# A change to a kernel

A Trainium2 kernel in Tile for eight cores. Each change is traced through the code before it is run; then its result is given, and at the end why.

## The inputs

From the reference program:

~~~python
kernel_name = 'mk_adaln_d2_jaxref_r8_30acf8'
~~~

The reference program's inputs, by name, type and shape, before any split over the cores:

~~~text
L0_attn_x: bfloat16 [4, 512, 256]
L0_attn_Wq: bfloat16 [256, 256]
L0_attn_Wk: bfloat16 [256, 256]
L0_attn_Wv: bfloat16 [256, 256]
L0_attn_Wo: bfloat16 [256, 256]
L0_attn_bo: bfloat16 [256]
L0_ffn_w_gate: bfloat16 [1024, 256]
L0_ffn_w_up: bfloat16 [1024, 256]
L0_ffn_w_down: bfloat16 [256, 1024]
L0_c: bfloat16 [4, 256]
L0_wmod: bfloat16 [256, 1536]
L1_attn_Wq: bfloat16 [1024, 256]
L1_attn_Wkv: bfloat16 [2048, 256]
L1_attn_q_scale: bfloat16 [128]
L1_attn_k_scale: bfloat16 [128]
L1_attn_Wg: bfloat16 [8, 256]
L1_attn_bg: bfloat16 [8]
L1_attn_Wo: bfloat16 [256, 1024]
L1_ffn_router_w: bfloat16 [8, 256]
L1_ffn_gate_up_proj: bfloat16 [8, 256, 1024]
L1_ffn_down_proj: bfloat16 [8, 512, 256]
L1_ffn_shared_gate_w: bfloat16 [256, 512]
L1_ffn_shared_up_w: bfloat16 [256, 512]
L1_ffn_shared_down_w: bfloat16 [512, 256]
L1_c: bfloat16 [4, 256]
L1_wmod: bfloat16 [256, 1536]
~~~

## The kernel

This version passes the check below. Parts that the changes do not touch are left out, as marked.

~~~python
from contextlib import ExitStack
import numpy as np
import ml_dtypes
from concourse import bass, mybir
from concourse.libnrt import (
    PhysicalAddress,
    get_dma_mask_from_physical,
    logical_to_physical_core_id,
)
from concourse.kernels.custom_comms.operand import DstId, remote_transfer
from concourse.kernels.custom_comms.mesh import tile_mesh_allgather_device
BF = mybir.dt.bfloat16
F32 = mybir.dt.float32
F32R = mybir.dt.float32r
HF = mybir.dt.float16
AF = mybir.ActivationFunctionType
ALU = mybir.AluOpType
AX = mybir.AxisListType
ET = mybir.EngineType
NEG = -1e30
I32 = mybir.dt.int32
GROUPS = [list(range(8))]
def input_shard_spec():
    ab = ("core_a", "core_b")
    return {
        "L0_attn_x": (ab, None, None),
        "L0_c": (ab, None),
        "L1_c": (ab, None),
        "L0_attn_Wq": (None, "hbm"),
        "L0_attn_Wk": (None, "hbm"),
        "L0_attn_Wv": (None, "hbm"),
    }
def _split3(v):
    bf = ml_dtypes.bfloat16
    v = v.astype(np.float32)
    a = v.astype(bf)
    r = v - a.astype(np.float32)
    b = r.astype(bf)
    c = (r - b.astype(np.float32)).astype(bf)
    return a, b, c
def _const_tables():
    bf = ml_dtypes.bfloat16
    i = np.arange(128)[:, None]
    j = np.arange(128)[None, :]
    wide = np.arange(256)[None, :]
    base = np.zeros((128, 896), np.float32)
    base[:, 0:128] = np.eye(128)
    base[:, 128:256] = np.where(j <= i, 0.0, NEG)
    win = np.where((wide >= i) & (wide <= i + 64), 0.0, NEG)
    base[:, 256:512] = win
    base[:, 768:896] = np.eye(128) * 0.0078125
    tab_a = np.stack([base, base])
    tab_a[0, :, 512:768] = np.where(wide >= 64, win, NEG)
    tab_a[1, :, 512:768] = win
    tab_b = np.zeros((2, 32, 1152), bf)
    pos = np.arange(512).astype(np.float32)
    for par in range(2):
# ... lines 58 to 63 left out
        tab_b[par, 24, 0:512] = 1
    return tab_a.astype(bf), tab_b
def kernel(tc, ins, outs):
    nc = tc.nc
# ... lines 68 to 77 left out
    with (
        tc.sbuf_pool(name="work", bufs=1) as S,
        tc.sbuf_pool(name="rot", bufs=2) as R,
    ):
        pools = {}
        def bank(nm, shape=(128, 512), dt=F32, tag="b"):
            return pools[tag].tile(list(shape), dt, name=nm, tag=tag)
        mid = bank
        stack = ExitStack()
        def phase(nm, **bufs):
            stack.close()
            for tag, n in bufs.items():
                pools[tag] = stack.enter_context(tc.psum_pool(name="p" + tag + nm, bufs=n))
        phase("a", b=2, t=1, o=1, f=2)
        x4 = S.tile([128, 4, 256], BF, name="x4", tag="tg2a")
# ... lines 93 to 97 left out
        c2 = S.tile([128, 2, 2], BF, name="c2")
        nc.scalar.dma_start(out=c2[:, 0, :], in_=ins["L0_c"][0, :].rearrange("(p t) -> p t", t=2))
        nc.scalar.dma_start(out=c2[:, 1, :], in_=ins["L1_c"][0, :].rearrange("(p t) -> p t", t=2))
        idall = S.tile([128, 130], F32, name="id32")
        id32 = idall[:, 0:128]
        wm0a = S.tile([128, 2, 512], BF, name="wm0a")
        wm0b = S.tile([128, 2, 1024], BF, name="wm0b", tag="tgva")
        wm1 = S.tile([128, 2, 1536], BF, name="wm1", tag="tg12a")
        def wm(L, t, m):
            if L:
                return wm1[:, t, 256 * m : 256 * m + 256]
            if m < 2:
                return wm0a[:, t, 256 * m : 256 * m + 256]
            return wm0b[:, t, 256 * m - 512 : 256 * m - 256]
        wm0 = ins["L0_wmod"][:, :].rearrange("(p t) f -> p t f", t=2)
        nc.sync.dma_start(out=wm0a[:], in_=wm0[:, :, 0:512])
        wqkv = S.tile([128, 3, 2, 128], BF, name="wqkv")
# ... lines 115 to 117 left out
        cb = S.tile([32, 1152], BF, name="cb", tag="tg3b")
        nc.sync.dma_start(out=cb[:], in_=cb_d[bass.ds(par, 1), :, :].rearrange("o p f -> p (o f)"))
        ca = S.tile([128, 896], BF, name="ca")
        nc.sync.dma_start(out=ca[:], in_=ca_d[bass.ds(par, 1), :, :].rearrange("o p f -> p (o f)"))
        nc.sync.dma_start(out=wm0b[:], in_=wm0[:, :, 512:1536])
        wo0 = S.tile([128, 2, 256], BF, name="wo0")
        nc.sync.dma_start(out=wo0[:], in_=ins["L0_attn_Wo"][:, :].rearrange("(s p) f -> p s f", s=2))
        bo = S.tile([128, 256], BF, name="bo")
        nc.sync.dma_start(out=bo[:], in_=ins["L0_attn_bo"][:].unsqueeze(0).to_broadcast([128, 256]))
        xw = S.tile([128, 3, 256], BF, name="xw")
# ... lines 128 to 132 left out
        gu_n = S.tile([128, 2, 4, 2, 256], BF, name="gu_n", tag="tg8a")
        for i, nm in enumerate(("L0_ffn_w_gate", "L0_ffn_w_up")):
            nc.sync.dma_start(out=gu_n[:, i], in_=ins[nm][:, :].rearrange("(k p t) d -> p k t d", p=128, t=2))
        wd_n = S.tile([128, 2, 1024], BF, name="wd_n", tag="tg4a")
        nc.sync.dma_start(out=wd_n[:], in_=ins["L0_ffn_w_down"][:, :].rearrange("(t p) h -> p t h", p=128))
        qkv_n = S.tile([128, 24, 256], BF, name="qkv_n", tag="tg12b")
        nc.sync.dma_start(out=qkv_n[:, 0:8], in_=ins["L1_attn_Wq"][:, :].rearrange("(h p) d -> p h d", p=128))
        nc.sync.dma_start(out=qkv_n[:, 8:24], in_=ins["L1_attn_Wkv"][:, :].rearrange("(h p) d -> p h d", p=128))
        wo_n = S.tile([128, 2, 1024], BF, name="wo_n", tag="tg4b")
        nc.sync.dma_start(out=wo_n[:], in_=ins["L1_attn_Wo"][:, :].rearrange("(t p) m -> p t m", p=128))
        rg_n = S.tile([16, 256], BF, name="rg_n")
        nc.sync.dma_start(out=rg_n[0:8, :], in_=ins["L1_attn_Wg"][:, :])
        nc.sync.dma_start(out=rg_n[8:16, :], in_=ins["L1_ffn_router_w"][:, :])
        bg = S.tile([128, 8], BF, name="bg")
        nc.sync.dma_start(out=bg[:], in_=ins["L1_attn_bg"][:].unsqueeze(0).to_broadcast([128, 8]))
        qks = S.tile([128, 2], BF, name="qks")
# ... lines 149 to 152 left out
        def load_expert(e):
            nc.sync.dma_start(
                out=egl[e // 6][:, e % 6], in_=ins["L1_ffn_gate_up_proj"][e].rearrange("(p t) f -> p t f", t=2)
            )
            nc.sync.dma_start(
                out=edl[e // 4][:, e % 4], in_=ins["L1_ffn_down_proj"][e].rearrange("(j p) f -> p j f", p=128)
            )
        egl[0] = S.tile([128, 6, 2, 1024], BF, name="egu0")
        edl[0] = S.tile([128, 4, 4, 256], BF, name="edn0")
# ... lines 162 to 167 left out
        mhalf = S.tile([128, 8], F32, name="mhalf")
        nc.vector.memset(mhalf[:], -0.5)
        mone = S.tile([128, 4], F32, name="mone")
        nc.gpsimd.memset(mone[:], -1.0)
        ones_b = S.tile([128, 128], BF, name="ones_b")
        nc.vector.memset(ones_b[:], 1.0)
        ones_r = S.tile([128, 2], F32R, name="ones_r")
        nc.vector.memset(ones_r[:].bitcast(F32), 1.0)
        modc, gat, rgat, scol = [None, None], [None, None], [None, None], [None, None]
        def silu_col(L):
            th = S.tile([128, 2], F32, name=f"th{L}")
            nc.scalar.activation(th[:], c2[:, L, :], AF.Tanh, scale=0.5)
            sc = S.tile([128, 2], F32, name=f"sc{L}")
            nc.vector.scalar_tensor_tensor(sc[:], th[:], 1.0, c2[:, L, :], ALU.add, ALU.mult)
            scb = S.tile([128, 2], HF, name=f"scb{L}")
            nc.vector.tensor_scalar(scb[:], sc[:], 0.5, None, ALU.mult)
            scol[L] = scb
        def modulation(L, m0, m1):
# ... lines 186 to 198 left out
            def evac():
                nc.vector.tensor_copy(mc[:, m0:m1].rearrange("p a b -> p (a b)"), pc[:, 0 : 2 * n])
                for m in range(m0, m1):
                    if m in (1, 4):
                        eng = nc.vector if m1 == 2 else nc.gpsimd
                        eng.tensor_scalar(mc[:, m, :], mc[:, m, :], 1.0, None, ALU.add)
                if m1 == 6 and L == 0:
                    gate_cols(L)
            return evac
        gmt = [None, None]
        def gate_cols(L):
            g = modc[L][:].rearrange("p (a b) c -> p a b c", b=3)[:, :, 2, :]
            gm = S.tile([128, 2, 2, 2], F32, name=f"gm{L}")
            gmt[L] = gm
            hi = S.tile([128, 2, 2], F32, name=f"ghi{L}")
            lo = S.tile([128, 2, 2], F32, name=f"glo{L}")
            sg = S.tile([128, 2, 2], F32, name=f"gsgn{L}")
            P = nc.gpsimd
# ... lines 217 to 225 left out
            gd = nc.dram_tensor(f"gate_rows{L}", [4, 256], F32)
# ... lines 227 to 230 left out
            gt = S.tile([128, 2, 2, 256], F32, name=f"gt{L}")
# ... lines 232 to 236 left out
        for L in range(2):
            modc[L] = S.tile([128, 6, 2], F32, name=f"mc{L}")
        def rsqrt(out, x, nm, shape):
            t1 = S.tile(shape, F32, name=nm + "t1")
            t2 = S.tile(shape, F32, name=nm + "t2")
            V = nc.vector
            steps = [
                lambda: V.tensor_scalar(out.bitcast(I32), x.bitcast(I32), -0.5, float(0x5F3759DF), ALU.mult, ALU.add)
            ]
            for _ in range(2):
                steps.append(lambda: V.scalar_tensor_tensor(t1[:], out, -0.5, out, ALU.mult, ALU.mult))
                steps.append(lambda: V.tensor_tensor(t2[:], t1[:], x, ALU.mult))
                steps.append(lambda: V.scalar_tensor_tensor(out, t2[:], 1.5, out, ALU.add, ALU.mult))
            return steps
        def layernorm_T(nm, tiles, emit, cols, pair=False, wide=False, after_stats=None, before_emit=None):
            n = len(tiles)
            st = S.tile([128, n, 6], F32, name=nm + "st")
            mv = S.tile([128, n, 2], F32, name=nm + "mv")
# ... lines 255 to 261 left out
            ve = S.tile([128, n], F32, name=nm + "ve")
            nc.vector.tensor_scalar(ve[:], mv[:, :, 1], 1e-5, None, ALU.add)
            rs = S.tile([128, n], F32, name=nm + "rs")
            nc.gpsimd.tensor_tensor(rs[:], ve[:], mhalf[:, 0:n], ALU.pow)
            nmr = S.tile([128, n], F32, name=nm + "nmr")
            nc.vector.scalar_tensor_tensor(nmr[:], mv[:, :, 0], -1.0, rs[:], ALU.mult, ALU.mult)
            total = sum(P for _, P in tiles)
            if pair:
                pts = [mid(nm + "pt", (128, 512))]
            else:
                pts = [bank(nm + "pt", tag="f" if wide else "b") for _ in range(2)]
            for i, (ap, P) in enumerate(tiles):
                xn = R.tile([128, 256], BF if pair else F32, name=nm + "xn", tag="xn", bufs=3)
# ... lines 275 to 282 left out
                dst = slice(cols[i], cols[i] + P)
                if pair:
                    nc.tensor.transpose(pts[0][:, dst], xn[0:P, :].bitcast(F32), id32[0:P, 0:P])
                else:
# ... lines 287 to 289 left out
            if before_emit:
                before_emit()
            if pair:
                pv = pts[0][:, 0:total].bitcast(BF).rearrange("p (t u) -> p t u", u=2)
                emit(0, pv[:, :, 0])
# ... lines 295 to 298 left out
        def mod_dve(out, src, mc, s_i, c_i, two):
            nc.vector.tensor_scalar(
                out, src, mc[:, c_i, two : two + 1], mc[:, s_i, two : two + 1], ALU.mult, ALU.add
            )
        def mod_act(out, src, mc, s_i, c_i, two):
            nc.scalar.activation(
                out, src, AF.Identity, bias=mc[:, s_i, two : two + 1], scale=mc[:, c_i, two : two + 1]
            )
        def mod_into(hT, mc, s_i, c_i):
            def emit(two, src):
                n = src.shape[-1]
                (mod_dve, mod_act)[two](hT[:, two, 0:n], src, mc, s_i, c_i, two)
            return emit
        hT = S.tile([128, 2, 2, 512], BF, name="hT", tag="tg_woT")
        h32 = [None, None]
        def emit_a0(two, src):
            h32[two] = R.tile([128, 512], F32, name="h32", tag="r2k", bufs=6)
            if two == 0:
                mod_dve(h32[0][:], src, modc[0], 0, 1, two)
                return
            mod_act(h32[1][:], src, modc[0], 0, 1, two)
            nc.scalar.copy(hT[:, 0, 0, :], h32[0][:])
            nc.vector.tensor_copy(hT[:, 0, 1, :], h32[1][:])
            nc.vector.tensor_tensor(hT[:, 1, 0, :], h32[0][:], hT[:, 0, 0, :], ALU.subtract)
            nc.gpsimd.tensor_tensor(hT[:, 1, 1, :], h32[1][:], hT[:, 0, 1, :], ALU.subtract)
            silu_col(1)
        wz = S.tile([128, 512], BF, name="wz")
        nc.vector.memset(wz[:], 0.0)
        def warm_pe(n, tag="b"):
            pwm = bank("pwm", tag=tag)
            for k in range(n):
                nc.tensor.matmul(pwm[:], ones_b[:], wz[:], start=True, stop=True, skip_group_check=True)
        wpad = S.tile([128, 2, 2, 8, 64], BF, name="wpad", tag="tg2c")
        nc.vector.memset(wpad[:], 0.0)
# ... lines 333 to 335 left out
        def a0_after():
            silu_col(0)
            for qk in range(2):
                for two in range(2):
                    src = wqkv[:, qk, two, :].rearrange("p (l d) -> p l d", d=16)
                    nc.scalar.activation(
                        wpad[:, qk, two, :, 0:48].rearrange("p l (r d) -> p l r d", d=16),
                        src.unsqueeze(2).to_broadcast([128, 8, 3, 16]), AF.Copy, scale=1.0 if qk else 0.25,
                    )
        def a0_before():
            modulation(0, 0, 2)()
        layernorm_T(
            "a0", [(x4[:, t, :], 128) for t in range(4)], emit_a0, [0, 128, 256, 384], wide=True,
            after_stats=a0_after, before_emit=a0_before,
        )
        QK = S.tile([128, 4, 2, 512], BF, name="QK", tag="tgQK")
        warm_pe(5)
        def proj_pair(p):
            pq = [None, None]
            for qk in (1, 0):
# ... lines 356 to 364 left out
                sel = 640 + 128 * p if qk else 512
                nc.tensor.matmul(pq[qk][:], cb[0:32, sel : sel + 128], cb[0:32, 0:512], start=False, stop=True)
            for qk in (1, 0):
                hi = R.tile([128, 512], BF, name="hi", tag="hi", bufs=2)
# ... lines 369 to 372 left out
        vhl = S.tile([128, 4, 8, 33], BF, name="vhl", tag="tgsgu")
        nc.gpsimd.memset(vhl[:, :, :, 32:33], 1.0)
        def proj_v():
            pv_ = bank("pv", (128, 4, 128), tag="f")
            for t in range(4):
                for two in range(2):
                    for hl in range(2):
                        nc.tensor.matmul(
                            pv_[:, t, :], hT[:, hl, two, 128 * t : 128 * t + 128], wqkv[:, 2, two, :],
                            start=(two == 0 and hl == 0), stop=(two == 1 and hl == 1),
                        )
            pvv = pv_[:].rearrange("p t (l d) -> p t l d", d=16)
            nc.scalar.copy(vhl[:, :, :, 0:16], pvv)
            nc.vector.tensor_tensor(vhl[:, :, :, 16:32], pvv, vhl[:, :, :, 0:16], ALU.subtract)
        fill = []
        pools["ftag"] = "f"
        def pair_T(nm, blocks, n):
            out = S.tile([128, n, 2, 128], BF, name=nm, tag="tg_" + nm)
            def group(b0):
                m = min(4, n - b0)
                pt = bank("ptw", (128, 4, 2, 128), BF, tag=pools["ftag"])
                for b in range(m):
                    src = blocks[b0 + b].rearrange("p (q u) -> p q u", u=2)
                    for two in range(2):
                        nc.tensor.transpose(pt[:, b, two, :], src[:, :, two], idb)
                copy = nc.scalar.copy
                return lambda: copy(out[:, b0 : b0 + m], pt[:, 0:m])
            for b0 in range(0, n, 4):
                fill.append(lambda b0=b0: group(b0))
            return out
        guT = pair_T("guT", [gu_n[:, i, k, t, :] for i in range(2) for k in range(4) for t in range(2)], 16)
        wdT = pair_T("wdT", [wd_n[:, t, 256 * k : 256 * k + 256] for k in range(4) for t in range(2)], 8)
        early, fill = fill, []
        qkvT = pair_T("qkvT", [qkv_n[:, h, :] for h in range(24)], 24)
        woT = S.tile([128, 8, 256], BF, name="woT", tag="tg_woT")
        def wo_fill(t):
            pt = bank("ptwo", (128, 8, 128), BF, tag=pools["ftag"])
            for h in range(8):
                nc.tensor.transpose(pt[:, h, :], wo_n[:, t, 128 * h : 128 * h + 128], idb)
            return lambda: nc.scalar.copy(woT[:, :, 128 * t : 128 * t + 128], pt[:])
        fill.append(lambda: wo_fill(0))
        fill.append(lambda: wo_fill(1))
        rgT = S.tile([128, 16, 2], BF, name="rgT")
        def rg_fill():
            prg = bank("prg", (128, 16), tag="f")
            nc.tensor.transpose(prg[:, 0:16], rg_n[:, :].bitcast(F32), id32[0:16, 0:16])
            return lambda: nc.vector.tensor_copy(rgT[:].rearrange("p a b -> p (a b)").bitcast(F32), prg[:, 0:16])
        late, g = fill, early
        fill = [lambda: modulation(0, 2, 6)] + g + [lambda: modulation(1, 0, 6), rg_fill]
        ctxp = S.tile([128, 576, 2], BF, name="ctxp")
        nc.gpsimd.memset(ctxp[:, 0:64, :], 0.0)
# ... lines 424 to 426 left out
        def stage_scores(u):
# ... lines 428 to 431 left out
            for b in range(2):
                nc.tensor.matmul(
                    ps[:, half * b : half * b + half, q0 : q0 + 128], idb,
                    causal.unsqueeze(1).to_broadcast([128, half, 128]), start=True, stop=False, skip_group_check=True,
                )
            for i in range(half):
                for b in range(2):
                    l = hl[half * b + i]
                    o = 64 * (l % 2)
                    nc.tensor.matmul(
                        ps[:, half * b + i, 0:n], QK[o : o + 64, l // 2, 0, q0 : q0 + 128], QK[o : o + 64, l // 2, 1, 0:n],
                        start=False, stop=True, tile_position=(o, 0), skip_group_check=True,
                    )
            nm = R.tile([128, 4], F32, name="nm", tag="nm", bufs=3)
            nc.vector.tensor_reduce(nm[:, 0:nh], ps[:, :, 0:n], AX.X, ALU.max, negate=True)
            st_nm[u] = nm
            st_p[u] = R.tile([128, 1024], HF, name="P", tag="r2k", bufs=6)
            return ps
        def stage_exp(u, ps):
            qt, hl = units[u]
            n = 128 * (qt + 1)
            for i in range(len(hl)):
                nc.scalar.activation(
                    st_p[u][:, n * i : n * i + n], ps[:, i, 0:n], AF.Exp, bias=st_nm[u][:, i : i + 1]
                )
        def stage_transpose(u):
            qt, hl = units[u]
            nb = (qt + 1) * len(hl)
            pt = pools["t"].tile([128, 8, 128], HF, name="pt", tag="t")
            pT = R.tile([128, 8, 128], HF, name="pTa", tag="r2k", bufs=6)
            for b in range(nb):
                nc.tensor.transpose(pt[:, b, :], st_p[u][:, 128 * b : 128 * b + 128], idh)
            nc.vector.tensor_copy(pT[:, 0:nb], pt[:, 0:nb])
            st_pt[u] = pT
        def stage_pv(u):
# ... lines 467 to 469 left out
            if first:
                st_po[qt] = pools["o"].tile([128, 8, 33], F32, name="po", tag="o")
            po = st_po[qt]
            for i, l in enumerate(hl):
                for kt in range(nk):
                    nc.tensor.matmul(
                        po[:, l, :], st_pt[u][:, i * nk + kt, :], vhl[:, kt, l, :],
                        start=(first and i == 0 and kt == 0), stop=(kt == nk - 1), skip_group_check=True,
                    )
            if 7 not in hl:
                return []
            cx = R.tile([128, 8, 16], F32, name="cx", tag="cx")
            def divide():
                ri = R.tile([128, 8], F32, name="ri", tag="ri")
                nc.vector.reciprocal(ri[:], po[:, :, 32])
                ct = R.tile([128, 8, 32], F32, name="ct", tag="ct")
                nc.vector.tensor_tensor(
                    ct[:], po[:, :, 0:32], ri[:].unsqueeze(2).to_broadcast([128, 8, 32]), ALU.mult
                )
                nc.vector.tensor_tensor(cx[:], ct[:, :, 0:16], ct[:, :, 16:32], ALU.add)
            c0 = 64 + 128 * qt
            pcx = []
            def turn():
                pcx.append(bank("pcx", (128, 128), tag="f"))
                nc.tensor.transpose(pcx[0][:], cx[:].rearrange("p a b -> p (a b)"), id32)
            def store():
                nc.scalar.copy(ctxp[:, c0 : c0 + 128, 0], pcx[0][:])
                nc.vector.tensor_tensor(
                    ctxp[:, c0 : c0 + 128, 1], pcx[0][:], ctxp[:, c0 : c0 + 128, 0], ALU.subtract
                )
            divide()
            return [turn, store]
        TT = [(0, 128, 64), (1, 128, 192), (2, 64, 0)]
        x1 = S.tile([128, 3, 256], F32, name="x1", tag="tgx1")
        tmpx = S.tile([128, 256], F32, name="tmpx", tag="tgbog")
        xb = S.tile([128, 3, 256], F32, name="xb", tag="tg3")
        def add_base(psum_ap, base_ap, P):
            nc.tensor.matmul(psum_ap, id32[0:P, 0:P], base_ap, start=True, stop=False, skip_group_check=True)
        nu = len(units)
        proj_pair(0)
# ... lines 510 to 513 left out
        for k in range(nu + 2):
# ... lines 515 to 531 left out
            if k >= 2:
                for f in [q.pop(0) for q in fin if q]:
                    f()
                fin.append(stage_pv(k - 2))
            if evac:
                evac()
# ... lines 538 to 544 left out
        for i, P, _ in TT:
            nc.tensor.matmul(
                pyx[0:P, 256 * i : 256 * i + 256], id32[0:P, 0:P], xb[0:P, i, :],
                start=(i != 1), stop=False, skip_group_check=True,
            )
        while fill:
# ... lines 551 to 554 left out
        junk = S.tile([128, 4], F32, name="junk")
        nc.scalar.activation(junk[0:64, 0:1], mhalf[0:64, 0:1], AF.Silu)
        ctxr = S.tile([128, 2, 320, 2], BF, name="ctxr")
        with tc.collective(replica_groups=GROUPS, shared_outs=[ctxr[:]], sems=1, stream="pair") as cc:
            for arm in tc.SwitchCoreId([ET.Pool]):
                me = arm.logical % 8
                base = arm.logical - me
                sp = me % 2
                transfers, taken = [], 0
                for r in (me, me ^ 1):
                    ph = logical_to_physical_core_id(base + r, arm.node_id_4, trn_type="TRN2")
                    free = get_dma_mask_from_physical(arm.pa.phys, ph) & ~taken
                    mine = [e for e in range(16) if free >> e & 1][:8]
# ... lines 568 to 570 left out
                    o = 256 * (r % 2)
                    transfers.append(
                        remote_transfer(
                            dst_ids=[DstId(rid=pa.rid, pnc=pa.pnc)],
# ... lines 575 to 583 left out
        for i, P, c0 in TT:
            py = pyx[:, 256 * i : 256 * i + 256]
            for s in range(2):
                for hl in range(2):
                    nc.tensor.matmul(
                        py[0:P, :], ctxr[:, s, c0 : c0 + P, hl], wo0[:, s, :],
                        start=False, stop=(s == 1 and hl == 1), skip_group_check=True,
                    )
        for i, P, c0 in TT:
# ... lines 593 to 600 left out
        x1g = S.tile([128, 3, 256], F32, name="x1g", tag="tg3")
# ... lines 602 to 607 left out
        sgu = S.tile([128, 2, 2, 512], BF, name="sgu", tag="tgsgu")
        nc.sync.dma_start(out=sgu[:, 0], in_=ins["L1_ffn_shared_gate_w"][:, :].rearrange("(p t) f -> p t f", t=2))
        nc.sync.dma_start(out=sgu[:, 1], in_=ins["L1_ffn_shared_up_w"][:, :].rearrange("(p t) f -> p t f", t=2))
        sdn = S.tile([128, 4, 256], BF, name="sdn", tag="tg2a")
        nc.sync.dma_start(out=sdn[:], in_=ins["L1_ffn_shared_down_w"][:, :].rearrange("(j p) f -> p j f", p=128))
        egl[1] = S.tile([128, 2, 2, 1024], BF, name="egu1", tag="tgQK")
        edl[1] = S.tile([128, 4, 4, 256], BF, name="edn1", tag="tg8a")
        for e in range(4, 8):
            load_expert(e)
        COLS = [0, 128, 256]
        h2T = S.tile([128, 2, 320], BF, name="h2T")
        def base_f0():
            for i, P, _ in TT:
                nc.tensor.matmul(
                    pyl[i][0:P, :], id32[0:P, 0:P], x1g[0:P, i, :], start=(i != 1), stop=False, skip_group_check=True
                )
        layernorm_T("f0", [(x1[0:P, i, :], P) for i, P, _ in TT], mod_into(h2T, modc[0], 3, 4), COLS, pair=True, after_stats=lambda: warm_pe(2), before_emit=base_f0)
        gT = S.tile([128, 8, 320], BF, name="gT", tag="tg5a")
        for j in range(8):
            pg_ = mid("pg_", (128, 320))
            pu_ = mid("pu_", (128, 320))
            for i, pp in enumerate((pg_, pu_)):
                for two in range(2):
# ... lines 631 to 633 left out
            si = R.tile([128, 320], BF, name="si", tag="si", bufs=2)
            nc.scalar.activation(si[:], pg_[:], AF.Silu)
            nc.vector.tensor_tensor(gT[:, j, :], pu_[:], si[:], ALU.mult)
        nc.scalar.activation(junk[:, 1:2], gT[:, 7, 0:1], AF.Exp)
        x2 = S.tile([128, 3, 256], F32, name="x2", tag="tg3b")
        for f in wo_evac:
            f()
        for i, P, _ in TT:
            py = pyl[i]
            for j in range(8):
                for t in range(2):
                    nc.tensor.matmul(
                        py[0:P, 128 * t : 128 * t + 128],
                        gT[:, j, COLS[i] : COLS[i] + P],
                        wdT[:, 2 * (j // 2) + t, j % 2, :],
                        start=False, stop=(j == 7), skip_group_check=True,
                    )
            nc.vector.tensor_tensor(x2[0:P, i, :], py[0:P, :], gat[0][0:P, 1, :], ALU.mult)
        h3T = S.tile([128, 2, 384], HF, name="h3T", tag="tg2c")
        nc.gpsimd.memset(h3T[:, :, 320:384], 0.0)
        layernorm_T("a1", [(x2[0:P, i, :], P) for i, P, _ in TT], mod_into(h3T, modc[1], 0, 1), [64, 192, 0], after_stats=lambda: warm_pe(12))
        man.enter_context(tc.manual_schedule(engines={ET.PE, ET.Activation, ET.DVE}))
        x2g = S.tile([128, 2, 256], F32, name="x2g", tag="tgx1")
        for i in range(2):
            nc.gpsimd.tensor_tensor(x2g[:, i, :], x2[:, i, :], rgat[1][:, 0, :], ALU.mult)
        qT = S.tile([128, 8, 256], HF, name="qT", tag="tg4a")
        kT = S.tile([128, 8, 384], HF, name="kT", tag="tg12a")
        sqk = S.tile([128, 1], F32, name="sqk")
        nc.gpsimd.tensor_tensor(sqk[:], qks[:, 0:1], qks[:, 1:2], ALU.mult)
        ksq = S.tile([128, 3, 8, 128], F32, name="ksq", tag="tg12b")
        nk01 = S.tile([128, 2, 8], F32, name="nk01")
        rk01 = S.tile([128, 2, 8], F32, name="rk01")
        nk2 = S.tile([128, 8], F32, name="nk2")
        rk2 = S.tile([128, 8], F32, name="rk2")
        nq = S.tile([128, 2, 8], F32, name="nq")
        rq8 = S.tile([128, 2, 8], F32, name="rq8")
        va = S.tile([128, 3, 8, 128], HF, name="va", tag="tgva")
        def project(nm, w0, kt):
            pk = [bank(nm) for _ in range(2)]
            for hb in range(2):
                for two in range(2):
                    nc.tensor.matmul(
                        pk[hb][:],
                        h3T[:, two, 128 * kt : 128 * kt + 128],
                        qkvT[:, w0 + 4 * hb : w0 + 4 + 4 * hb, two, :],
                        start=(two == 0), stop=(two == 1),
                    )
            return [x[:].rearrange("p (h d) -> p h d", d=128) for x in pk]
        pkl = {}
        def k_square(kt):
            P = 64 if kt == 2 else 128
            pkl[kt] = project("pk", 8, kt)
            for hb in range(2):
                sl = ksq[0:P, kt, 4 * hb : 4 * hb + 4]
                nc.scalar.activation(sl, pkl[kt][hb][0:P], AF.Square)
        def k_sums(kt):
            P = 64 if kt == 2 else 128
            for hb in range(2):
                sl = ksq[0:P, kt, 4 * hb : 4 * hb + 4]
                if kt < 2:
                    nc.vector.tensor_reduce(nk01[:, kt, 4 * hb : 4 * hb + 4], sl, AX.X, ALU.add)
                else:
                    nc.vector.tensor_reduce(nk2[0:P, 4 * hb : 4 * hb + 4], sl, AX.X, ALU.add)
        def k_normal(kt):
            P = 64 if kt == 2 else 128
            kn = R.tile([128, 8, 128], HF, name="kn", tag="r2k", bufs=6)
            pt = []
            def half(hb):
                r = rk01[:, kt, 4 * hb : 4 * hb + 4] if kt < 2 else rk2[0:P, 4 * hb : 4 * hb + 4]
                nc.vector.tensor_tensor(
                    kn[0:P, 4 * hb : 4 * hb + 4], pkl[kt][hb][0:P],
                    r.unsqueeze(2).to_broadcast([P, 4, 128]), ALU.mult,
                )
                if not pt:
                    pt.append(bank("ptk", (128, 8, 128), HF))
                for h in range(4 * hb, 4 * hb + 4):
                    nc.tensor.transpose(pt[0][:, h, 0:P], kn[0:P, h, :], idh[0:P, 0:P])
                if hb == 1:
                    nc.scalar.copy(kT[:, :, 128 * kt : 128 * kt + P], pt[0][:, :, 0:P])
            return [lambda: half(0), lambda: half(1)]
        def v_tile(kt):
            pv = project("pvb", 16, kt)
            for hb in range(2):
                nc.scalar.copy(va[:, kt, 4 * hb : 4 * hb + 4], pv[hb])
        pssl = []
        def q_pair(h0):
# ... lines 720 to 726 left out
            sq = R.tile([128, 2, 256], F32R, name="sq", tag="r2k", bufs=6)
            nc.scalar.activation(sq[:], pq[:], AF.Square)
            dst = qT[:, h0 : h0 + 2, :]
            if h0 >= 4:
                nc.scalar.activation(dst, pq[:], AF.Copy, scale=sqk[:, 0:1])
                return sq, None
            return sq, lambda: nc.vector.tensor_scalar(dst, pq[:], sqk[:, 0:1], None, ALU.mult)
        def q_sums(h0, sq):
            if not pssl:
                pssl.append(bank("pss", (128, 2, 8, 2)))
            for h2 in range(2):
                for i in range(2):
                    nc.tensor.matmul(
                        pssl[0][:, i, h0 + h2, :], sq[:, h2, 128 * i : 128 * i + 128], ones_r[:],
                        start=True, stop=True, skip_group_check=True,
                    )
        def interleave(a, b):
            a, b = list(a), list(b)
            while a or b:
                for z in (a, b):
                    if z:
                        z.pop(0)()
        V = nc.vector
# ... lines 750 to 754 left out
        for h0 in (0, 2):
            sq, ev = q_pair(h0)
            sqs.append(sq)
            qe.append(ev)
        V.tensor_scalar(nk01[:], nk01[:], 1e-24, None, ALU.max)
        st = rsqrt(rk01[:], nk01[:], "rk01", [128, 2, 8])
        interleave(st[:3], qe)
        q_sums(0, sqs[0])
        for h0 in (4, 6):
            sqs.append(q_pair(h0)[0])
        for f in st[3:]:
            f()
        for i in (1, 2, 3):
            q_sums(2 * i, sqs[i])
        st = [lambda: V.tensor_scalar(nq[:], pssl[0][:, :, :, 0], 1.0 / 64, 1e-24 / 64, ALU.mult, ALU.max)]
        st += rsqrt(rq8[:], nq[:], "rq8", [128, 2, 8])
        kn0 = k_normal(0) + k_normal(1)
        kn0[0]()
        kn0[1]()
        interleave(st, kn0[2:])
        gsig = S.tile([128, 2, 8], F32, name="gsig")
        def out_gates():
            pgt = mid("pgt", (128, 2, 8))
            for i in range(2):
                for two in range(2):
                    nc.tensor.matmul(
                        pgt[:, i, :], h3T[:, two, 64 + 128 * i : 192 + 128 * i], rgT[:, 0:8, two],
                        start=(two == 0), stop=(two == 1), skip_group_check=True,
                    )
            gz = S.tile([128, 2, 8], F32, name="gz")
            nc.vector.tensor_tensor(gz[:], pgt[:], bg[:].unsqueeze(1).to_broadcast([128, 2, 8]), ALU.add)
            nc.scalar.activation(gsig[:], gz[:], AF.Tanh, scale=0.5)
            nc.vector.tensor_scalar(gsig[:], gsig[:], 1.0, 0.5, ALU.add, ALU.mult)
        x3 = S.tile([128, 2, 256], F32, name="x3", tag="tg3")
        asum = S.tile([128, 2, 8], F32, name="asum")
        pa, oT, st_pt1 = [None, None], [None, None], {}
        for i in range(2):
            pa[i] = R.tile([128, 8, 256], HF, name="pa", tag="pT", bufs=2)
            nc.gpsimd.memset(pa[i][:, :, 192:256], 0.0)
        def a_scores(u):
            i, hp = divmod(u, 4)
            k0, h0 = 128 * i, 2 * hp
            ps = bank("ps1", (128, 2, 192))
            nc.tensor.matmul(
                ps[:], idb, mask1[i][:, 0:192].unsqueeze(1).to_broadcast([128, 2, 192]),
                start=True, stop=False, skip_group_check=True,
            )
            for hq in range(2):
                nc.tensor.matmul(
                    ps[:, hq, :], qT[:, h0 + hq, k0 : k0 + 128], kT[:, h0 + hq, k0 : k0 + 192],
                    start=False, stop=True, skip_group_check=True,
                )
            nm = R.tile([128, 2], F32, name="nm1", tag="nm1", bufs=3)
            nc.vector.tensor_reduce(nm[:], ps[:], AX.X, ALU.max, negate=True)
            nb = R.tile([128, 2], F32, name="nb1", tag="nb1", bufs=3)
            nc.vector.tensor_tensor(nb[:], nm[:], rq8[:, i, h0 : h0 + 2], ALU.mult)
            return ps, nb
        def a_exp(u, ps, nb):
            i, hp = divmod(u, 4)
            h0 = 2 * hp
            for hq in range(2):
                nc.scalar.activation(
                    pa[i][:, h0 + hq, 0:192], ps[:, hq, :], AF.Exp,
                    bias=nb[:, hq : hq + 1], scale=rq8[:, i, h0 + hq : h0 + hq + 1],
                    accum_out=asum[:, i, h0 + hq : h0 + hq + 1],
                )
        def a_norm(u):
            i, hp = divmod(u, 4)
            h0 = 2 * hp
            rr = R.tile([128, 2], F32, name="rr1", tag="rr1", bufs=3)
            nc.vector.reciprocal(rr[:], asum[:, i, h0 : h0 + 2])
            nc.vector.tensor_tensor(rr[:], rr[:], gsig[:, i, h0 : h0 + 2], ALU.mult)
            for hq in range(2):
                dst = pa[i][:, h0 + hq, 0:192]
                eng = nc.vector if hq or u > 5 else nc.gpsimd
                eng.tensor_scalar(dst, dst, rr[:, hq : hq + 1], None, ALU.mult)
        def a_transpose(u):
            i, hp = divmod(u, 4)
            pt = bank("pt1", (128, 2, 2, 128), HF)
            for hq in range(2):
                for ch in range(2):
                    nc.tensor.transpose(
                        pt[:, hq, ch, :], pa[i][:, 2 * hp + hq, 128 * ch : 128 * ch + 128], idh
                    )
            pT = R.tile([128, 2, 2, 128], HF, name="pT1", tag="r2k", bufs=6)
            nc.vector.tensor_copy(pT[:], pt[:])
            st_pt1[u] = pT
        pyl = []
        def a_out(u):
            i, hp = divmod(u, 4)
            for h in (2 * hp, 2 * hp + 1):
                nc.tensor.matmul(
                    pyl[i][:], oT[i][:, h, :], woT[:, h, :], start=False, stop=(h == 7), skip_group_check=True
                )
            if hp == 3:
                nc.vector.tensor_tensor(x3[:, i, :], pyl[i][:], gat[1][:, 0, :], ALU.mult)
        def a_pv(u):
            i, hp = divmod(u, 4)
            pT = st_pt1[u]
            if hp == 0:
                oT[i] = R.tile([128, 8, 128], HF, name="oT", tag="r2k", bufs=6)
                pyl.append(bank("py3", (128, 256)))
                add_base(pyl[i][:], x2g[:, i, :], 128)
            po = bank("po1", (128, 2, 128))
            for hq in range(2):
                for ch in range(2):
                    nc.tensor.matmul(
                        po[:, hq, :], va[:, i + ch, 2 * hp + hq, :], pT[:, hq, ch, :],
                        start=(hq == 0 and ch == 0), stop=(ch == 1), skip_group_check=True,
                    )
            nc.scalar.copy(oT[i][:, 2 * hp : 2 * hp + 2, :], po[:])
        st_a = {0: a_scores(0)}
        out_gates()
        rt32 = S.tile([128, 2, 8], F32, name="rt32")
        nc.gpsimd.tensor_copy(rt32[:], rgT[:, 8:16, :].rearrange("p e u -> p u e"))
        hs2 = S.tile([128, 2, 4, 128], BF, name="hs2", tag="tgx1")
        msk2 = S.tile([128, 2, 8, 128], BF, name="msk2", tag="tg4b")
        xe2 = S.tile([128, 2, 8, 2, 128], HF, name="xe2", tag="tg_guT")
        he2 = S.tile([128, 3, 8, 128], BF, name="he2", tag="tg12b")
        he1 = S.tile([128, 5, 8, 128], BF, name="he1", tag="tg12c")
        ob = S.tile([128, 2, 256], BF, name="ob", tag="tgbog")
        x3g = S.tile([128, 2, 256], F32, name="x3g", tag="tgx3g")
        allo = S.tile([128, 2, 8, 256], BF, name="allo", tag="tg_qkvT")
        ov = outs[0][:, :, :].rearrange("b s f -> (b s) f").rearrange("(r t p) f -> t p r f", p=128, t=2)
        h4l, hF, rt = {}, {}, {}
        ln = {}
        def norm_a(i):
            st = S.tile([128, 6], F32, name=f"f1st{i}")
            mv = S.tile([128, 2], F32, name=f"f1mv{i}")
            ve = S.tile([128, 1], F32, name=f"f1ve{i}")
            rs = S.tile([128, 1], F32, name=f"f1rs{i}")
            nc.vector.bn_stats(st[:], x3[:, i, :])
            nc.vector.bn_aggr(mv[:], st[:])
            nc.vector.tensor_scalar(ve[:], mv[:, 1:2], 1e-5, None, ALU.add)
            nc.gpsimd.tensor_tensor(rs[:], ve[:], mhalf[:, 0:1], ALU.pow)
            nc.gpsimd.tensor_tensor(x3g[:, i, :], x3[:, i, :], rgat[1][:, 1, :], ALU.mult)
            ln[i] = mv, rs
        def norm_b(i):
            mv, rs = ln[i]
            h4T = S.tile([128, 2, 128], HF, name=f"h4T{i}")
            h4F = S.tile([128, 2, 128], F32, name=f"h4F{i}")
            h4l[i], hF[i] = h4T, h4F
            xn = R.tile([128, 256], F32, name="f1xn", tag="xn", bufs=3)
            nc.vector.tensor_scalar(xn[:], x3[:, i, :], mv[:, 0:1], rs[:, 0:1], ALU.subtract, ALU.mult)
            xv = xn[:].rearrange("p (q u) -> p q u", u=2)
            pts = [bank("f1pt", (128, 128)) for _ in range(2)]
            for two in range(2):
                nc.tensor.transpose(pts[two][:], xv[:, :, two], id32)
            mod_dve(h4F[:, 0, :], pts[0][:], modc[1], 3, 4, 0)
            mod_act(h4F[:, 1, :], pts[1][:], modc[1], 3, 4, 1)
            nc.scalar.copy(h4T[:, 1, :], h4F[:, 1, :])
            nc.gpsimd.tensor_copy(h4T[:, 0, :], h4F[:, 0, :])
        def router(i):
            h4T, h4F = h4l[i], hF[i]
            plg = mid("plg", (128, 8))
            for two in range(2):
                nc.tensor.matmul(plg[:], h4F[:, two, :], rt32[:, two, :], start=(two == 0), stop=(two == 1))
            lg = S.tile([128, 8], F32, name=f"lg{i}")
            nc.vector.tensor_copy(lg[:], plg[:])
            mx = S.tile([128, 1], F32, name=f"mx{i}")
            nc.vector.tensor_reduce(mx[:], lg[:], AX.X, ALU.max)
            sgm = S.tile([128, 1], F32, name=f"sgm{i}")
            nc.scalar.activation(sgm[:], mx[:], AF.Tanh, scale=0.5)
            eq = S.tile([128, 8], F32, name=f"eq{i}")
            nc.vector.tensor_scalar(eq[:], lg[:], mx[:, 0:1], None, ALU.is_equal)
            cum = S.tile([128, 8], F32, name=f"cum{i}")
            nc.vector.tensor_tensor_scan(cum[:], eq[:], eq[:], 0.0, ALU.add, ALU.bypass)
            oh = S.tile([128, 8], BF, name=f"oh{i}")
            nc.vector.scalar_tensor_tensor(oh[:], cum[:], 1.0, eq[:], ALU.is_le, ALU.mult)
            sg16 = S.tile([128, 1], HF, name=f"sg16{i}")
            nc.vector.tensor_scalar(sg16[:], sgm[:], 1.0, 0.5, ALU.add, ALU.mult)
            rt[i] = oh, sg16
        def masks(i):
            h4T = h4l[i]
            oh, sg16 = rt[i]
            psc = mid("psc", (128, 128))
            nc.tensor.matmul(psc[:], sg16[:, 0:1].to_broadcast([128, 128]), idh, start=True, stop=True)
            xs = S.tile([128, 2, 128], HF, name=f"xs{i}")
            nc.vector.tensor_tensor(
                xs[:], psc[:].unsqueeze(1).to_broadcast([128, 2, 128]), h4T[:], ALU.mult
            )
            msk, xe = msk2[:, i], xe2[:, i]
            for q in range(2):
                pmk = mid("pmk", (128, 4, 128))
                for e in range(4):
                    nc.tensor.matmul(
                        pmk[:, e, :], oh[:, 4 * q + e : 4 * q + e + 1].to_broadcast([128, 128]), idb,
                        start=True, stop=True,
                    )
                m4 = msk[:, 4 * q : 4 * q + 4]
                nc.scalar.copy(m4, pmk[:])
                for two in range(2):
                    nc.vector.tensor_tensor(
                        xe[:, 4 * q : 4 * q + 4, two, :], xs[:, two, :].unsqueeze(1).to_broadcast([128, 4, 128]), m4,
                        ALU.mult,
                    )
        hs, pym = {}, {}
        def shared(i):
            h4T = h4l[i]
            hs[i] = hs2[:, i]
            for j in range(4):
                pgs = mid("pgs", (128, 2, 128))
                for g in range(2):
                    for two in range(2):
                        nc.tensor.matmul(
                            pgs[:, g, :], sgu[:, g, two, 128 * j : 128 * j + 128], h4T[:, two, :],
                            start=(two == 0), stop=(two == 1), skip_group_check=True,
                        )
                si = R.tile([128, 128], BF, name="sis", tag="si", bufs=2)
                nc.scalar.activation(si[:], pgs[:, 0, :], AF.Silu)
                nc.vector.tensor_tensor(hs[i][:, j, :], pgs[:, 1, :], si[:], ALU.mult)
        def base(i):
            pym[i] = mid("py4", (128, 256))
            add_base(pym[i][:], x3g[:, i, :], 128)
        def shared_down(i):
            for j in range(4):
                nc.tensor.matmul(
                    pym[i][:], hs[i][:, j, :], sdn[:, j, :], start=False, stop=False, skip_group_check=True
                )
        def main(i, between=()):
            between = list(between)
            msk, xe, py = msk2[:, i], xe2[:, i], pym[i]
            he = [he2[:, 0], he2[:, 1], he2[:, 2], he1[:, 0]] if i == 0 else [he1[:, 1 + j] for j in range(4)]
            for j in range(4):
                pge = mid("pge", (128, 2, 128))
                for g in range(2):
                    for e in range(8):
                        for two in range(2):
                            f0 = 512 * g + 128 * j
                            nc.tensor.matmul(
                                pge[:, g, :], egl[e // 6][:, e % 6, two, f0 : f0 + 128], xe[:, e, two, :],
                                start=(e == 0 and two == 0), stop=(e == 7 and two == 1), skip_group_check=True,
                            )
                si = R.tile([128, 128], BF, name="sie", tag="si", bufs=2)
                nc.scalar.activation(si[:], pge[:, 0, :], AF.Silu)
                hr = R.tile([128, 128], BF, name="hr", tag="hr", bufs=2)
                nc.vector.tensor_tensor(hr[:], pge[:, 1, :], si[:], ALU.mult)
                nc.vector.tensor_tensor(he[j], hr[:].unsqueeze(1).to_broadcast([128, 8, 128]), msk, ALU.mult)
                if between:
                    between.pop(0)()
                if j > 0:
                    down(i, j - 1, py, he)
            down(i, 3, py, he)
            nc.vector.tensor_tensor(ob[:, i, :], py[:], gat[1][:, 1, :], ALU.mult)
            tile_mesh_allgather_device(
                tc, allo[:, i], ob[:, i, :], "R p f -> S p R f", replica_groups=GROUPS, stream=f"out{i}"
            )
            nc.sync.dma_start(out=ov[i], in_=allo[:, i])
        def down(i, j, py, he):
            for e in range(8):
                nc.tensor.matmul(
                    py[:], he[j][:, e, :], edl[e // 4][:, e % 4, j, :],
                    start=False, stop=(j == 3 and e == 7), skip_group_check=True,
                )
        for u in range(12):
            if u + 1 < 8:
                st_a[u + 1] = a_scores(u + 1)
            if u < 8:
                a_exp(u, *st_a[u])
            if u < 2:
                v_tile(u)
            if u == 1:
                k_square(2)
                k_sums(2)
                nc.gpsimd.tensor_scalar(nk2[0:64], nk2[0:64], 1e-24, None, ALU.max)
                nc.gpsimd.tensor_tensor(rk2[0:64], nk2[0:64], mhalf[0:64], ALU.pow)
            if u == 2:
                for f in k_normal(2):
                    f()
                v_tile(2)
            if 0 <= u - 1 < 8:
                a_norm(u - 1)
            if 0 <= u - 2 < 8:
                a_transpose(u - 2)
            if 0 <= u - 3 < 8:
                a_pv(u - 3)
            if 0 <= u - 4 < 8:
                a_out(u - 4)
            if u == 8:
                norm_a(0)
            if u == 9:
                norm_b(0)
            if u == 10:
                router(0)
            if u == 11:
                norm_a(1)
        nc.scalar.activation(junk[:, 2:3], hF[0][:, 1, 0:1], AF.Silu)
        masks(0)
        base(0)
        shared(0)
        norm_b(1)
        shared_down(0)
        main(0, [lambda: router(1), lambda: masks(1), lambda: (base(1), shared(1)), lambda: shared_down(1)])
        main(1)
        man.close()
        stack.close()
~~~

## The check

Each version is built for the chip and then run in the instruction-level simulator with its race detector on. The run must end, and the outputs must be finite and agree with the reference within bounds. A version can fail by a data race, a semaphore race, a deadlock, NaN or inf, wrong values, a read of memory that it has not written, or a refusal by the build. The simulator fills memory that was never written with NaN and refuses most reads of bytes that still belong to an earlier tile. Tile gives a tile its slot at its first write; tiles of one tag take their slots in the order in which the code first writes them, while other ready work may be reordered; a deadlock over slots is found when the kernel is built.

## Change 1, to the kernel above

~~~diff
--- before.py
+++ after.py
@@ -952,17 +952,25 @@
         def shared(i):
             h4T = h4l[i]
             hs[i] = hs2[:, i]
-            for j in range(4):
-                pgs = mid("pgs", (128, 2, 128))
-                for g in range(2):
-                    for two in range(2):
-                        nc.tensor.matmul(
-                            pgs[:, g, :], sgu[:, g, two, 128 * j : 128 * j + 128], h4T[:, two, :],
-                            start=(two == 0), stop=(two == 1), skip_group_check=True,
-                        )
-                si = R.tile([128, 128], BF, name="sis", tag="si", bufs=2)
-                nc.scalar.activation(si[:], pgs[:, 0, :], AF.Silu)
-                nc.vector.tensor_tensor(hs[i][:, j, :], pgs[:, 1, :], si[:], ALU.mult)
+            todo = []
+            def pair(jj):
+                pgs = mid("pgs", (128, 2, 2, 128))
+                for j in range(2):
+                    f0 = 128 * (2 * jj + j)
+                    for g in range(2):
+                        for two in range(2):
+                            nc.tensor.matmul(
+                                pgs[:, j, g, :], sgu[:, g, two, f0 : f0 + 128], h4T[:, two, :],
+                                start=(two == 0), stop=(two == 1), skip_group_check=True,
+                            )
+                si = R.tile([128, 2, 128], BF, name="sis", tag="sis", bufs=2)
+                nc.scalar.activation(si[:], pgs[:, :, 0, :], AF.Silu)
+                todo.append(
+                    lambda: nc.vector.tensor_tensor(hs[i][:, 2 * jj : 2 * jj + 2, :], pgs[:, :, 1, :], si[:], ALU.mult)
+                )
+            pair(0)
+            pair(1)
+            return todo
         def base(i):
             pym[i] = mid("py4", (128, 256))
             add_base(pym[i][:], x3g[:, i, :], 128)
@@ -1030,21 +1038,30 @@
                 a_pv(u - 3)
             if 0 <= u - 4 < 8:
                 a_out(u - 4)
-            if u == 8:
+            if u == 7:
                 norm_a(0)
             if u == 9:
                 norm_b(0)
             if u == 10:
                 router(0)
-            if u == 11:
-                norm_a(1)
-        nc.scalar.activation(junk[:, 2:3], hF[0][:, 1, 0:1], AF.Silu)
+                nc.scalar.activation(junk[:, 2:3], hF[0][:, 1, 0:1], AF.Silu)
+                base(0)
+                todo = shared(0)
         masks(0)
-        base(0)
-        shared(0)
-        norm_b(1)
-        shared_down(0)
-        main(0, [lambda: router(1), lambda: masks(1), lambda: (base(1), shared(1)), lambda: shared_down(1)])
+        norm_a(1)
+        def step0():
+            norm_b(1)
+            for f in todo:
+                f()
+            router(1)
+        def step1():
+            shared_down(0)
+            masks(1)
+        def step2():
+            base(1)
+            for f in shared(1):
+                f()
+        main(0, [step0, step1, step2, lambda: shared_down(1)])
         main(1)
         man.close()
         stack.close()
~~~

### Trace

1. The hunks, in order.
 - `shared(i)`: four `pgs` tiles (128, 2, 128) become two of (128, 2, 2, 128), tag "b". The Silu output moves from tag "si" to a new tag "sis", bufs=2, shape [128, 2, 128]. The multiplies into `hs2` are returned as closures in `todo`.
 - `norm_a(0)` moves from u == 8 to u == 7.
 - The junk Silu, `base(0)` and `shared(0)` move into u == 10, after `router(0)`.
 - `norm_a(1)` now follows `masks(0)`. `norm_b(1)`, the multiplies of `shared(0)` and `router(1)` form `step0`; `shared_down(0)` and `masks(1)` form `step1`; `base(1)` and `shared(1)` form `step2`.

2. The size of `pgs`: 2·2·128 = 512 fp32 = 2048 bytes, exactly one bank. Each matmul writes 128 columns of it, so no output crosses a bank.

3. Do four start flags in one bank lose sums? The Trainium skill's PSUM page states that a first matmul clears the written-bits of the whole bank on its quadrants but leaves the data. The loops run j, g, two, with `start=(two == 0), stop=(two == 1)`. For jj=0 the order is (0,0) two 0, two 1, then (0,1), (1,0), (1,1). Each group receives its second matmul before the next group's start, and TensorE matmuls complete in program order. No finished region is touched again, so all four sums stay.

4. Shapes of the readers. `pgs[:, :, 0, :]` is [128, 2, 128], as is `si[:]`. The multiply reads `pgs[:, :, 1, :]` (PSUM) and `si` (SBUF), and writes `hs[i][:, 2 * jj : 2 * jj + 2, :]`, which is [128, 2, 128] of [128, 4, 128]. One PSUM tensor input on VectorE is legal, and the bf16 outputs go to SBUF. With jj=0 and 1 the slices 0:2 and 2:4 cover all four j. Weight columns `f0 = 128 * (2 * jj + j)` run 0, 128, 256, 384, as before.

5. Do the closures catch the wrong tiles? `jj`, `pgs` and `si` are locals of each `pair` call, and `i` is the parameter of `shared`. Each lambda therefore keeps its own. `todo` inside `shared` is local; the outer `todo = shared(0)` is assigned at u == 10, before `step0` runs inside `main(0)`.

6. ScalarE and VectorE both read a `pgs` bank. The Silu is issued after all eight matmuls of its pair and Tile orders same-bank accesses by two engines. The multiply also reads `si`, which the Silu writes, so the two reads are never simultaneous.

7. Does `norm_a(0)` at u == 7 read `x3[:, 0, :]` too early? In trip u=7, `a_out(u - 4)` is `a_out(3)`: i=0, hp=3, and it executes `nc.vector.tensor_tensor(x3[:, i, :], pyl[i][:], ...)`. The test `if u == 7` stands after it in the same trip. The bytes are written first in the code and the dependency is tracked. `x3g[:, 0, :]` is written there by GpSimd and read by `base(0)` at u=10.

8. Trip u=10: `a_pv(7)`, `a_out(6)`, `router(0)`, junk, `base(0)`, `shared(0)`. The junk activation reads `hF[0][:, 1, 0:1]`, written by `norm_b(0)` at u=9 through `mod_act(h4F[:, 1, :], ...)`. `shared(0)` reads `h4T`, both halves of which are written at u=9. `sgu` is loaded long before.

9. Trip u=11: `a_out(7)` writes `x3[:, 1, :]`. Then `masks(0)` uses `rt[0]` from u=10, and `norm_a(1)` reads `x3[:, 1, :]` and writes `x3g[:, 1, :]`. `norm_b(1)` in `step0` finds `ln[1]`.

10. Main trips. j=0: `pge`, `he[0]`, then `step0`: `norm_b(1)`, the two multiplies into `hs2[:, 0]`, `router(1)`. j=1: `step1` runs `shared_down(0)`, which reads `hs2[:, 0]` (complete), then `masks(1)` with `rt[1]` and `h4l[1]`; afterwards `down(0, 0)`. j=2: `base(1)` creates `pym[1]`, and `shared(1)` fills `hs2[:, 1]`. j=3: `shared_down(1)` reads it. `main(1)` then finds `pym[1]`, masks and `xe`.

11. The `pym[0]` chain: `add_base` starts at u=10, `shared_down(0)` adds with start=False, then `down` for j=0..3, with stop at the last. Does anything clear its bits in between? Other tiles own other banks, because PSUM tiles are padded to a bank, so the base survives.

12. Can bank slots deadlock, now that two `pgs` are held until `step0`? PE, ScalarE and VectorE are in manual order. Program-order live tiles: after u=10, py4 plus two `pgs` (3), and py3 of i=1 until `a_out(7)` (4). In `masks(0)`: 3 plus `psc` or a `pmk`, 4 to 5. In `main(0)` j=0: 3 plus `pge`; then in `norm_b(1)` 3 plus two `f1pt` = 5, with `pge` already read by `hr`. In `step2`: two py4 and two `pgs` = 4.

13. The bufs of "b" in this phase are in an unprinted line. The printed code bounds it: when `kn0[0]()` first writes `ptk`, two banks each of `pkl[0]` and `pkl[1]` still await their `half` reads, and `pss` awaits the `nq` read. That is six live banks in the passing version. A peak of 5 fits, and every wait for a slot points to an earlier instruction.

14. Tag "sis": two slots are taken by `shared(0)`, released by the multiplies in `step0`; `shared(1)` in `step2` takes them afterwards. Tag "si" loses a user, leaving `sie` with its own read before the next. New space is 2·512 = 1024 bytes per partition. The total cannot be formed from the printed lines; growth is small.

15. Tag "tgx1": `x1`, `x2g`, `hs2` in that order. `x2g` is last read by `add_base` for i=1 in `a_pv(4)` at u=7, while `hs2` is first written in `step0`. Reading `hs2[:, i]` as an AP earlier writes nothing.

16. Does moving the junk Silu break a later Tanh in `router(1)`? Table loads are placed before every activation that needs one, as the Trainium skill's ScalarE page states. The cost is time only.

17. Weighing: no fault was found on the printed lines. The riskiest new access is the late VectorE read of the two held `pgs` banks, closed by the loop over `todo` in `step0` preceding `shared_down(0)` in `step1`, with five banks at most in use. The remaining doubt is the extra 1 KiB of SBUF. The forecast is a pass.

Verdict before the run: it passes the check (chance of passing: 83 in 100).

### Result

The version passed the check.

## Why change 1 passed

A near version deadlocked:

~~~text
concourse.bass_interp.DeadlockException: Deadlock detected!
Tile sie_2338 (needed by I-2339, InstActivation from kernel.py::997) is waiting for a slot of tag 'si' of pool 'rot' (bufs=2); all of that tag's slots are held by sis_2260, sis_2271.
If the tiles on a line above must be live at the same time, raise bufs= for their tag or give some of them another tag.
Core 0, ins I-2341, InstTensorTensor from kernel.py::999 deadlocked waiting for instruction I-2339, InstActivation from kernel.py::997 to complete in instruction I-2341
[cut]
~~~

From that version to this one:

~~~diff
--- before.py
+++ after.py
@@ -964,5 +964,5 @@
                                 start=(two == 0), stop=(two == 1), skip_group_check=True,
                             )
-                si = R.tile([128, 2, 128], BF, name="sis", tag="si", bufs=2)
+                si = R.tile([128, 2, 128], BF, name="sis", tag="sis", bufs=2)
                 nc.scalar.activation(si[:], pgs[:, :, 0, :], AF.Silu)
                 todo.append(
~~~

The tightest place is the deferred use of the two Silu outputs. `shared(0)` writes two `sis` tiles, and the multiplies that read them last wait in `todo` until `step0`. `main(0)` calls `step0` by `between.pop(0)()` only after its j=0 code has written a `sie` tile (`tag="si", bufs=2`) and multiplied it into `hr`.

The near version put `sis` under `tag="si"` too. Its message says both slots of that tag were held by `sis_2260, sis_2271` while `sie_2338` waited for one. I-2341, an InstTensorTensor, waited for activation I-2339; it is likely the `hr` multiply. VectorE is under `tc.manual_schedule`, so the `todo` multiplies that would free the slots stand behind that multiply, which closes the circle.

The rule comes from the code and the message: tiles of one tag share its `bufs` slots, and a slot is free only after the tile's last access, here its last reader. With `tag="sis", bufs=2` the two held tiles use their own slots, `sie` finds one in "si", and `step0` is reached. `shared(1)` takes the "sis" slots in `step2`, after `step0` has released them.

The two `pgs` banks are held equally long; the printed counts leave room for them, and the pass agrees.

On a chip. No chip run of this version is shown, and a pass in the simulator leaves that open.

The trace in hindsight. Step 14 decides the case: it gives "sis" two slots and finds their release in `step0`. It does not name the circle that a shared "si" would make, and step 17 ranks the `pgs` banks above it.

Step 13 is false: "That is six live banks". `half(0)` reads `pkl[0][0]` before the `ptk` transposes, so that bank can be free. Left are `pkl[0][1]`, two of `pkl[1]`, `pss` and `ptk`: five, which still covers the peak of 5.

Step 14 is false in "leaving `sie`": the layer-0 loop over `gT` also writes `si` under that tag, earlier.

Step 13 also leans on the left-out lines that call `k_square`. The pass settles the doubts over bank slots and the added 1024 bytes in this build.

To carry over. When a change defers the last reader of rotating tiles under a manual schedule, check whether another tile of the same tag must be written before that reader in an engine's order. If it must, and the held tiles fill `bufs`, the build deadlocks unless they have slots of their own.
